# A change to a kernel

A Trainium2 kernel in Tile for eight cores. Each change is traced through the code before it is run; then its result is given, and at the end why.

## The inputs

From the reference program:

~~~python
kernel_name = 'mk_cond_seq_d2_seqx_r4_e12c2b'
~~~

The reference program's inputs, by name, type and shape, before any split over the cores:

~~~text
x: bfloat16 [8, 512, 288]
cond_1152: bfloat16 [8, 288]
L0_cond_W_qkv: bfloat16 [288, 864]
L0_cond_b_qkv: bfloat16 [864]
L0_cond_W_proj: bfloat16 [288, 288]
L0_cond_b_proj: bfloat16 [288]
L0_cond_W_fc1: bfloat16 [288, 1152]
L0_cond_b_fc1: bfloat16 [1152]
L0_cond_W_fc2: bfloat16 [1152, 288]
L0_cond_b_fc2: bfloat16 [288]
L0_cond_W_ada: bfloat16 [288, 1728]
L0_cond_b_ada: bfloat16 [1728]
L1_cond_ln1_w: bfloat16 [288]
L1_cond_ln1_b: bfloat16 [288]
L1_cond_wq: bfloat16 [288, 288]
L1_cond_wk: bfloat16 [288, 288]
L1_cond_wv: bfloat16 [288, 288]
L1_cond_wo: bfloat16 [288, 288]
L1_cond_wo_b: bfloat16 [288]
L1_cond_ln2_w: bfloat16 [288]
L1_cond_ln2_b: bfloat16 [288]
L1_cond_fc1_w: bfloat16 [288, 1152]
L1_cond_fc1_b: bfloat16 [1152]
L1_cond_fc2_w: bfloat16 [1152, 288]
L1_cond_fc2_b: bfloat16 [288]
L1_cond_ada_w: bfloat16 [288, 1728]
L1_cond_ada_b: bfloat16 [1728]
~~~

## The kernel

This version passes the check below.

~~~python
from concourse import mybir
from concourse.replica_groups import get_cc_xor_peer_info
F32 = mybir.dt.float32
F16 = mybir.dt.float16
BF16 = mybir.dt.bfloat16
ACT = mybir.ActivationFunctionType
ALU = mybir.AluOpType
AX = mybir.AxisListType
C, T, H, D, FF = 288, 512, 16, 18, 1152
CH = 96
RZ_MIN, RZ_MAX = 1e-30, 1e26
SHIFT = 127.0
def input_shard_spec():
    b = ("core_a", "core_b", "hbm")
    return {"x": (b, None, None), "cond_1152": (b, None)}
def kernel(tc, ins, outs):
    nc = tc.nc
    out = outs[0]
    with (
        tc.sbuf_pool(name="const", bufs=1) as cp,
        tc.sbuf_pool(name="work", bufs=1) as wk,
        tc.sbuf_pool(name="pbuf", bufs=3) as pbuf,
        tc.psum_pool(name="pst", bufs=2) as pst,
        tc.psum_pool(name="pss", bufs=1) as pss,
        tc.psum_pool(name="pso", bufs=1) as pso,
    ):
        U32 = mybir.dt.uint32
        x_in = cp.tile([128, 4, C], BF16, name="x_in")
        vrow = cp.tile([61, CH], BF16, name="vrow")
        xsrc = ins["x"][0].rearrange("(p t) c -> p t c", t=4)
        nc.scalar.dma_start(out=vrow[0:3, :], in_=ins["cond_1152"][0, :].rearrange("(j p) -> j p", p=CH))
        nc.scalar.dma_start(out=vrow[3:21, :], in_=ins["L0_cond_b_ada"][:].rearrange("(j p) -> j p", p=CH))
        nc.sync.dma_start(out=x_in[:], in_=xsrc)
        nc.scalar.preload_act_table_set("exp_and_others")
        psum_rr = dict(tags=("x", "s0", "s1"), i=0)
        def ptile(shape, dt, name):
            tag = psum_rr["tags"][psum_rr["i"] % len(psum_rr["tags"])]
            psum_rr["i"] += 1
            return pss.tile(shape, dt, name=name, tag=tag)
        names = [
            dict(wada="W_ada", bada="b_ada", wp="W_proj", bp="b_proj", w1="W_fc1", b1="b_fc1", w2="W_fc2", b2="b_fc2", eps=1e-6),
            dict(wada="ada_w", bada="ada_b", wp="wo", bp="wo_b", w1="fc1_w", b1="fc1_b", w2="fc2_w", b2="fc2_b", eps=1e-5),
        ]
        L = []
        for l in range(2):
            d = {k: (ins[f"L{l}_cond_{v}"] if k != "eps" else v) for k, v in names[l].items()}
            t = {}
            t["wada"] = cp.tile([CH + 1, 3, 6 * C], BF16, name=f"wada{l}")
            t["wqk"] = cp.tile([CH + 1, 2, 3, 4, 4, 32], BF16, name=f"wqk{l}")
            t["wqs"] = cp.tile([CH + 1, 3, 3 * C], BF16, name=f"wqs{l}")
            t["wv"] = t["wqs"][:, :, 2 * C:3 * C]
            t["wp"] = cp.tile([CH + 1, 3, C], BF16, name=f"wp{l}")
            t["w1"] = cp.tile([CH + 1, 3, FF], BF16, name=f"w1{l}")
            t["w2"] = cp.tile([128, 9, C], BF16, name=f"w2{l}")
            t["b2"] = cp.tile([128, C], BF16, name=f"b2{l}")
            L.append((d, t))
        def zero(eng, ap):
            eng.memset(ap.bitcast(U32), 0)
        id32 = cp.tile([128, 128], F32, name="id32")
        id16 = cp.tile([128, 128], F16, name="id16")
        idb = cp.tile([128, 128], BF16, name="idb")
        ones32 = cp.tile([128, 1], F32, name="ones32")
        mhalf = cp.tile([128, 2], F32, name="mhalf")
        dz = cp.tile([128, T], F16, name="dz")
        KM = cp.tile([128, 4, 4, T], F16, name="KM")
        csb = cp.tile([CH + 1, 3, 128], F16, name="csb")
        hTs = [wk.tile([CH + 1, 3, T], F16, name=f"hT{l}") for l in range(2)]
        h2T = wk.tile([CH + 1, 3, T], F16, name="h2T")
        OT = wk.tile([CH + 1, 3, T], F16, name="OT")
        Vs = [wk.tile([128, 4, H, D + 1], F16, name=f"V{l}") for l in range(2)]
        m_pad = wk.tile([128, 4, 4, 128], F16, name="m_pad")
        def km_zero(eng, g):
            zero(eng, KM[:, g, :, :].rearrange("p h t -> p (h t)"))
        def wqk_zero(eng, l, i):
            zero(eng, L[l][1]["wqk"][:, i].rearrange("p c g h d -> p (c g h d)"))
        def wqk_rows(eng, l):
            w = L[l][1]["wqk"]
            eng.memset(w[CH:CH + 1, 1, 2, :, :, 0:1], 1.0)
            if l == 0:
                eng.memset(w[CH:CH + 1, 0, 2, :, :, 0:1], -SHIFT)
        def ones_of(t_):
            nc.gpsimd.memset(t_[CH:CH + 1, 2, :], 1.0)
        zero(nc.gpsimd, id32[:])
        nc.gpsimd.affine_select(out=id32[:], in_=id32[:], compare_op=ALU.not_equal, fill=1.0, base=0, pattern=[[-1, 128]], channel_multiplier=1)
        wqk_zero(nc.gpsimd, 0, 1)
        ones_of(hTs[0])
        nc.gpsimd.memset(Vs[0][:, :, :, D:D + 1], 1.0)
        zero(nc.vector, dz[:])
        nc.vector.memset(ones32[:], 1.0)
        nc.vector.memset(mhalf[:], -0.5)
        km_zero(nc.vector, 0)
        nc.vector.tensor_copy(idb[:], id32[:])
        nc.vector.tensor_copy(id16[:], id32[:])
        def kx(c):
            return CH + 1 if c == 2 else CH
        def wsrc(ap):
            return ap[:, :].rearrange("(c p) n -> p c n", p=CH)
        def row(ap):
            return ap[:].rearrange("(o n) -> o n", o=1)
        def load_a(l):
            d, t = L[l]
            nc.sync.dma_start(out=t["wada"][0:CH, :, 0:2 * C], in_=wsrc(d["wada"])[:, :, 0:2 * C])
            if l == 0:
                nc.sync.dma_start(out=t["wqs"][CH:CH + 1, 2, :], in_=row(ins["L0_cond_b_qkv"]))
                nc.sync.dma_start(out=t["wqs"][0:CH, :, :], in_=wsrc(ins["L0_cond_W_qkv"]))
            else:
                for i, w in enumerate(("wq", "wk", "wv")):
                    nc.sync.dma_start(out=t["wqs"][0:CH, :, i * C:(i + 1) * C], in_=wsrc(ins["L1_cond_" + w]))
        def load_b(l):
            d, t = L[l]
            nc.sync.dma_start(out=t["wada"][0:CH, :, 2 * C:], in_=wsrc(d["wada"])[:, :, 2 * C:])
            nc.sync.dma_start(out=t["wada"][CH:CH + 1, 2, :], in_=row(d["bada"]))
            nc.sync.dma_start(out=t["wp"][0:CH, :, :], in_=wsrc(d["wp"]))
            nc.sync.dma_start(out=t["wp"][CH:CH + 1, 2, :], in_=row(d["bp"]))
            nc.sync.dma_start(out=t["w1"][0:CH, :, :], in_=wsrc(d["w1"]))
            nc.sync.dma_start(out=t["w1"][CH:CH + 1, 2, :], in_=row(d["b1"]))
            nc.sync.dma_start(out=t["w2"][:], in_=d["w2"][:, :].rearrange("(c p) n -> p c n", p=128))
            nc.sync.dma_start(out=t["b2"][:], in_=row(d["b2"]).broadcast_to([128, C]))
        load_a(0)
        load_b(0)
        rows = {"ada0": 3}
        r = 21
        for nm, key, n in (("L1_cond_ada_b", "ada1", 18), ("L1_cond_ln1_w", "ln1_w", 3), ("L1_cond_ln1_b", "ln1_b", 3),
                           ("L1_cond_ln2_w", "ln2_w", 3), ("L1_cond_ln2_b", "ln2_b", 3)):
            nc.sync.dma_start(out=vrow[r:r + n, :], in_=ins[nm][:].rearrange("(j p) -> j p", p=CH))
            rows[key] = r
            r += n
        load_a(1)
        load_b(1)
        def pad_w(l, i, c, copy):
            t = L[l][1]
            copy(t["wqk"][0:kx(c), i, c, :, :, 1:D + 1],
                 t["wqs"][0:kx(c), c, i * C:(i + 1) * C].rearrange("p (g h d) -> p g h d", g=4, h=4))
        vT = cp.tile([CH, 64], F32, name="vT")
        def vcols(a, b):
            ps = ptile([CH, 64], BF16, "vT_ps")
            nc.tensor.transpose(ps[:, 0:b], vrow[0:b, :], idb[0:b, 0:b])
            nc.vector.tensor_copy(vT[:, a:b], ps[:, a:b])
        ex = cp.tile([CH, 3], F32, name="ex")
        cs = cp.tile([CH, 3], F16, name="cs")
        def silu():
            nc.vector.tensor_scalar_add(ex[:], ex[:], 1.0)
            nc.vector.reciprocal(ex[:], ex[:])
            nc.vector.tensor_mul(cs[:], vT[:, 0:3], ex[:])
        ads = [cp.tile([CH, 18], F32, name=f"ad{l}") for l in range(2)]
        def ada_cols(l, part):
            d, t = L[l]
            a = 9 * part
            ps = ptile([CH, 6], F32, "adac")
            for j in range(6):
                for c in range(3):
                    nc.tensor.matmul(ps[:, j:j + 1], lhsT=t["wada"][0:CH, c, (a + j) * CH:(a + j + 1) * CH], rhs=cs[:, c:c + 1],
                                     start=(c == 0), stop=(c == 2))
            ad = ads[l]
            br = rows[f"ada{l}"]
            nc.vector.tensor_add(ad[:, a:a + 6], ps[:], vT[:, br + a:br + a + 6])
            nc.vector.tensor_scalar_add(ad[:, a + 3:a + 6], ad[:, a + 3:a + 6], 1.0)
            if l == 1:
                w, b = rows[f"ln{part + 1}_w"], rows[f"ln{part + 1}_b"]
                tmp = cp.tile([CH, 3], F32, name=f"lnb{part}")
                nc.vector.tensor_mul(tmp[:], ad[:, a + 3:a + 6], vT[:, b:b + 3])
                nc.vector.tensor_add(ad[:, a:a + 3], ad[:, a:a + 3], tmp[:])
                nc.vector.tensor_mul(ad[:, a + 3:a + 6], ad[:, a + 3:a + 6], vT[:, w:w + 3])
        def gate_rows(l, s):
            d, t = L[l]
            ps = ptile([128, C], F32, "gps")
            for c in range(3):
                nc.tensor.matmul(ps[:], lhsT=csb[0:kx(c), c, :], rhs=t["wada"][0:kx(c), c, s * C:(s + 1) * C], start=(c == 0), stop=(c == 2))
            g = t[f"g{s}"] = cp.tile([128, C], F32, name=f"g{s}_{l}")
            nc.vector.tensor_copy(g[:], ps[:])
        for l in range(2):
            L[l][1]["wpf"] = cp.tile([CH + 1, 3, C], F16, name=f"wpf{l}")
            L[l][1]["w2f"] = cp.tile([128, 9, C], F16, name=f"w2f{l}")
            L[l][1]["gb2"] = cp.tile([128, C], F32, name=f"gb2{l}")
        def fold_wp(l, eng):
            t = L[l][1]
            for c in range(3):
                eng.tensor_mul(t["wpf"][0:kx(c), c, :], t["wp"][0:kx(c), c, :], t["g2"][0:kx(c), :])
        def fold_w2(l, j0, j1, eng):
            t = L[l][1]
            for j in range(j0, j1):
                eng.tensor_mul(t["w2f"][:, j, :], t["w2"][:, j, :], t["g5"][:])
        def fold_b2(l, eng):
            t = L[l][1]
            eng.tensor_mul(t["gb2"][:], t["b2"][:], t["g5"][:])
        def cols(hh):
            return slice(hh * 256, hh * 256 + 256)
        sc_exp = float(D) ** -0.5
        misc = pso.tile([128, 512], F32, name="misc")
        mtv = misc[:, 320:448].bitcast(F16)
        def dummies(n):
            ps = ptile([128, T], F32, "dummy")
            for _ in range(n):
                nc.tensor.matmul(ps[:], lhsT=dz[:, 0:128], rhs=dz[:], start=True, stop=True)
        class LN:
            def __init__(self, x_t, l, part, dst, hh):
                self.x, self.l, self.a, self.dst, self.hh = x_t, l, 9 * part, dst, hh
                self.mv = wk.tile([128, 2, 2], F32, name="bnmv", bufs=2)
                self.rstd = wk.tile([128, 2], F32, name="rstd", bufs=2)
                self.ve = wk.tile([128, 2], F32, name="ve", bufs=2)
                self.xn = wk.tile([128, 2, C], F16, name="xn", bufs=2)
            def s1t(self, i):
                st = wk.tile([128, 6], F32, name="bnst", bufs=4)
                nc.vector.bn_stats(out=st[:], in_=self.x[:, 2 * self.hh + i, :])
                nc.vector.bn_aggr(out=self.mv[:, i, :], in_=st[:])
                nc.vector.tensor_scalar_add(self.ve[:, i:i + 1], self.mv[:, i, 1:2], L[self.l][0]["eps"])
            def pw(self, i0=0, i1=2):
                nc.gpsimd.tensor_tensor(out=self.rstd[:, i0:i1], in0=self.ve[:, i0:i1], in1=mhalf[:, i0:i1], op=ALU.pow)
            def s1(self):
                self.s1t(0)
                self.s1t(1)
                self.pw()
            def s2t(self, i):
                nc.vector.tensor_scalar(out=self.xn[:, i, :], in0=self.x[:, 2 * self.hh + i, :], scalar1=self.mv[:, i, 0:1],
                                        scalar2=self.rstd[:, i:i + 1], op0=ALU.subtract, op1=ALU.mult)
            def s2(self):
                self.s2t(0)
                self.s2t(1)
            def s3t(self, i, act):
                ad, a, dst = ads[self.l], self.a, self.dst
                tp = ptile([CH, 3, 128], F16, "tp")
                c0 = self.hh * 256 + i * 128
                for c in range(3):
                    nc.tensor.transpose(tp[:, c, :], self.xn[:, i, c * CH:(c + 1) * CH], id16[:])
                for c in range(3):
                    if act:
                        nc.scalar.activation(dst[0:CH, c, c0:c0 + 128], tp[:, c, :], ACT.Identity,
                                             bias=ad[:, a + c:a + c + 1], scale=ad[:, a + 3 + c:a + 4 + c])
                    else:
                        nc.vector.tensor_scalar(out=dst[0:CH, c, c0:c0 + 128], in0=tp[:, c, :],
                                                scalar1=ad[:, a + 3 + c:a + 4 + c], scalar2=ad[:, a + c:a + c + 1], op0=ALU.mult, op1=ALU.add)
            def s3(self, act=(True, False)):
                self.s3t(0, act[0])
                self.s3t(1, act[1])
        rzs = wk.tile([128, 8, 2, 4, 1], F32, name="rzs")
        Ot = wk.tile([128, 4, C], F16, name="O")
        QKt = wk.tile([128, 4, 2, T], F16, name="QK")
        class Layer:
            def __init__(self, l, x_t):
                self.l, self.x = l, x_t
                self.t = L[l][1]
                self.QK = QKt
                self.V = Vs[l]
                self.O = Ot
                self.x1 = wk.tile([128, 4, C], F32, name=f"x1_{l}")
                self.x2 = wk.tile([128, 4, C], F32 if l == 0 else BF16, name=f"x2_{l}")
                self.hT = hTs[l]
                self.P = {}
                self.ops = {}
                self.u = {}
                self.x1g = {}
            def qk_proj(self, g, hh, act=True, dve_mask=False):
                w = self.t["wqk"]
                ps = ptile([128, 2, 256], F32, "qkp")
                for i in range(2):
                    for c in range(3):
                        nc.tensor.matmul(ps[:, i, :], lhsT=w[0:kx(c), i, c, g, :, :].rearrange("p a b -> p (a b)"),
                                         rhs=self.hT[0:kx(c), c, cols(hh)], start=(c == 0), stop=(c == 2))
                (nc.scalar.copy if act else nc.vector.tensor_copy)(self.QK[:, g, :, cols(hh)], ps[:])
                for h in range(4):
                    b = 32 * h
                    (nc.vector if dve_mask else nc.gpsimd).tensor_copy(KM[b:b + 32, g, h, cols(hh)], self.QK[b:b + 32, g, 1, cols(hh)])
            def qk_first(self, g, hh):
                w = self.t["wqk"]
                for i in (1, 0):
                    ps = ptile([128, 256], F32, "qkp1")
                    for c in range(3):
                        nc.tensor.matmul(ps[:], lhsT=w[0:kx(c), i, c, g, :, :].rearrange("p a b -> p (a b)"),
                                         rhs=self.hT[0:kx(c), c, cols(hh)], start=(c == 0), stop=(c == 2))
                    nc.scalar.copy(self.QK[:, g, i, cols(hh)], ps[:])
                    if i == 1:
                        for h in range(4):
                            b = 32 * h
                            nc.vector.tensor_copy(KM[b:b + 32, g, h, cols(hh)], self.QK[b:b + 32, g, 1, cols(hh)])
            def v_proj(self, t, act=True):
                ps = ptile([128, C], F32, "vp")
                for c in range(3):
                    nc.tensor.matmul(ps[:], lhsT=self.hT[0:kx(c), c, t * 128:(t + 1) * 128], rhs=self.t["wv"][0:kx(c), c, :],
                                     start=(c == 0), stop=(c == 2))
                (nc.scalar.copy if act else nc.vector.tensor_copy)(self.V[:, t, :, 0:D], ps[:].rearrange("p (h d) -> p h d", h=H))
            def max_unit(self, g, t, h):
                s = pss.tile([128, T], F32, name="s", tag=f"s{h % 2}")
                b = 32 * h
                nc.tensor.matmul(s[:], lhsT=self.QK[:, g, 0, t * 128:(t + 1) * 128], rhs=KM[:, g, h, :],
                                 start=True, stop=True)
                nc.vector.tensor_reduce(out=m_pad[:, t, g, b:b + 1], in_=s[:], axis=AX.X, op=ALU.max, negate=True)
            def max_apply_t(self, n):
                g, hh = n % 4, n // 4
                for i in range(2):
                    nc.tensor.transpose(mtv[:, i * 128:(i + 1) * 128], m_pad[:, 2 * hh + i, g, :], id16[:])
            def max_apply(self, n):
                g, hh = n % 4, n // 4
                nc.vector.tensor_add(self.QK[:, g, 0, cols(hh)], mtv[:], self.QK[:, g, 0, cols(hh)])
            def maxes(self, n):
                g, hh = n % 4, n // 4
                return [(lambda t=t, h=h: self.max_unit(g, t, h)) for t in (2 * hh, 2 * hh + 1) for h in range(4)]
            def exp_unit(self, n, pr, kk):
                g, hh = n % 4, n // 4
                if kk == 0:
                    self.P[n, pr] = pbuf.tile([128, 2, 4, 256], BF16, name="P")
                P = self.P[n, pr]
                st = pst.tile([128, 2, T], F32, name="st", tag="st")
                for j in range(2):
                    for k2 in range(2):
                        kt = 2 * kk + k2
                        nc.tensor.matmul(st[:, j, k2 * 256:(k2 + 1) * 256], lhsT=KM[:, g, 2 * pr + j, kt * 128:(kt + 1) * 128],
                                         rhs=self.QK[:, g, 0, cols(hh)], start=True, stop=True)
                nc.scalar.activation(P[:, :, 2 * kk:2 * kk + 2, :].rearrange("p a b c -> p a (b c)"), st[:], ACT.Exp, scale=sc_exp)
            def opsv(self, n):
                c0 = (n % 2) * 160
                return misc[:, c0:c0 + 152].rearrange("p (i h d) -> p i h d", i=2, h=4)
            def av(self, n, pr, half=None):
                g = n % 4
                ops = self.opsv(n)
                P = self.P[n, pr]
                for j in (0, 1) if half is None else (half,):
                    h = 2 * pr + j
                    for i in range(2):
                        for kt in range(4):
                            nc.tensor.matmul(ops[:, i, h, :], lhsT=P[:, j, kt, i * 128:(i + 1) * 128],
                                             rhs=self.V[:, kt, 4 * g + h, :], start=(kt == 0), stop=(kt == 3))
            def norm(self, n):
                g, hh = n % 4, n // 4
                ops = self.opsv(n)
                rz = rzs[:, n, :, :, :]
                nc.vector.reciprocal(rz, ops[:, :, :, D:D + 1])
                nc.vector.tensor_mul(self.O[:, 2 * hh:2 * hh + 2, g * 72:(g + 1) * 72].rearrange("p t (h d) -> p t h d", h=4),
                                     ops[:, :, :, 0:D], rz.broadcast_to([128, 2, 4, D]))
            def stream(self):
                ev = []
                for n in range(8):
                    p = 8 * n
                    ev += [(p + j, f) for j, f in enumerate(self.maxes(n))]
                    ev.append((p + 9.2, lambda n=n: self.max_apply_t(n)))
                    ev.append((p + 9.21, lambda n=n: self.max_apply(n)))
                    for pr in range(2):
                        for kk in range(2):
                            ev.append((p + 11.1 + 4 * pr + 2 * kk, lambda n=n, pr=pr, kk=kk: self.exp_unit(n, pr, kk)))
                        for j in range(2):
                            ev.append((p + 16.1 + 4 * pr + 2 * j, lambda n=n, pr=pr, j=j: self.av(n, pr, j)))
                    ev.append((p + 23.6, lambda n=n: self.norm(n)))
                return ev
            def stream0(self):
                ev = []
                for n in range(8):
                    for pr in range(2):
                        for kk in range(2):
                            k = 2 * kk + pr if n == 0 else 2 * pr + kk
                            ev.append((4 * n + k, lambda n=n, pr=pr, kk=kk: self.exp_unit(n, pr, kk)))
                        ev.append((4 * n + (pr + 4.2 if n == 0 else 2 * pr + 3.2), lambda n=n, pr=pr: self.av(n, pr)))
                    ev.append((4 * n + 6.2, lambda n=n: self.norm(n)))
                return ev
            def op1(self, hh, act=(True, False)):
                for i in range(2):
                    t = 2 * hh + i
                    tp = ptile([CH, 3, 128], F16, "otp")
                    for c in range(3):
                        nc.tensor.transpose(tp[:, c, :], self.O[:, t, c * CH:(c + 1) * CH], id16[:])
                    (nc.scalar.copy if act[i] else nc.vector.tensor_copy)(OT[0:CH, :, t * 128:(t + 1) * 128], tp[:])
            def op2(self, hh, tiles=(0, 1)):
                for i in tiles:
                    t = 2 * hh + i
                    pp = ptile([128, C], F32, "pp")
                    for c in range(3):
                        nc.tensor.matmul(pp[:], lhsT=OT[0:kx(c), c, t * 128:(t + 1) * 128], rhs=self.t["wpf"][0:kx(c), c, :],
                                         start=(c == 0), stop=(c == 2))
                    nc.vector.tensor_add(self.x1[:, t, :], pp[:], self.x[:, t, :])
            def f0(self, hh):
                if hh not in self.u:
                    self.u[hh] = wk.tile([128, 9, 256], F16, name="u", bufs=2)
                    self.x1g[hh] = wk.tile([128, 2, C], F32, name="x1g", bufs=2)
                x1g = self.x1g[hh]
                for i in range(2):
                    nc.gpsimd.tensor_add(x1g[:, i, :], self.x1[:, 2 * hh + i, :], self.t["gb2"][:])
            def f1m(self, hh, j0, i):
                if i == 0:
                    self.fp = pst.tile([128, 4, 256], F32, name="fp", tag="st")
                for c in range(3):
                    nc.tensor.matmul(self.fp[:, i, :], lhsT=self.t["w1"][0:kx(c), c, (j0 + i) * 128:(j0 + i + 1) * 128],
                                     rhs=h2T[0:kx(c), c, cols(hh)], start=(c == 0), stop=(c == 2))
            def f1g(self, hh, j0):
                n = min(4, 9 - j0)
                nc.scalar.activation(self.u[hh][:, j0:j0 + n, :], self.fp[:, 0:n, :], ACT.Gelu_apprx_tanh if self.l == 0 else ACT.Gelu)
            def f1(self, hh, j0):
                for i in range(min(4, 9 - j0)):
                    self.f1m(hh, j0, i)
                self.f1g(hh, j0)
            def f2(self, hh, i):
                pp = ptile([128, C], F32, "fp2")
                for j in range(9):
                    nc.tensor.matmul(pp[:], lhsT=self.u[hh][:, j, i * 128:(i + 1) * 128], rhs=self.t["w2f"][:, j, :],
                                     start=(j == 0), stop=(j == 8))
                nc.vector.tensor_add(self.x2[:, 2 * hh + i, :], pp[:], self.x1g[hh][:, i, :])
        l0 = Layer(0, x_in)
        l1 = Layer(1, l0.x2)
        def csb_fill():
            nc.vector.memset(csb[CH:CH + 1, 2, :], 1.0)
            for c in range(3):
                nc.vector.tensor_copy(csb[0:CH, c, :], cs[:, c:c + 1].broadcast_to([CH, 128]))
        def emit(ev):
            for _, f in sorted(ev, key=lambda e: e[0]):
                f()
        def exact_l0():
            for hh in range(2):
                for g in range(4):
                    l0.qk_proj(g, hh)
            for n in range(8):
                for f in l0.maxes(n):
                    f()
                l0.max_apply_t(n)
                l0.max_apply(n)
                for pr in range(2):
                    l0.exp_unit(n, pr, 0)
                    l0.exp_unit(n, pr, 1)
                    l0.av(n, pr)
                l0.norm(n)
            for hh in range(2):
                l0.op1(hh)
                l0.op2(hh)
            ln = LN(l0.x1, 0, 1, h2T, 0)
            ln.s1()
            ln.s2()
            ln.s3()
            l0.f0(0)
            for j0 in (0, 4, 8):
                l0.f1(0, j0)
        lnA = {}
        def half_a1(ly, p, st):
            def mk():
                lnA[ly.l] = LN(ly.x1, ly.l, 1, h2T, 0)
                lnA[ly.l].s1()
            return [(p, lambda: ly.op1(0, (ly.l == 1, ly.l == 1))), (p + st, lambda: ly.op2(0)), (p + 2 * st, mk), (p + 3.4 * st, lambda: lnA[ly.l].s2()),
                    (p + 3.9 * st, lambda: lnA[ly.l].s3((ly.l == 1, ly.l == 1))), (p + 3.5 * st, lambda: ly.f0(0))]
        def half_a2(ly, p, st):
            ev = []
            for j in range(9):
                ev.append((p + st * j / 2, lambda j=j: ly.f1m(0, j - j % 4, j % 4)))
                if j in (3, 7, 8):
                    ev.append((p + st * (j / 2 + 0.1), lambda j=j: ly.f1g(0, j - j % 4)))
            ev += [(p + 9.2 * st, lambda: ly.f2(0, 0)), (p + 11.2 * st, lambda: ly.f2(0, 1))]
            return ev
        def qkv_fill(ly):
            return [(8.4, lambda: ly.v_proj(0)), (9.4, lambda: ly.v_proj(1)), (10.4, lambda: ly.v_proj(2)), (11.4, lambda: ly.v_proj(3)),
                    (3.4, lambda: ly.qk_proj(2, 0)), (5.4, lambda: ly.qk_proj(2, 1)),
                    (12.4, lambda: ly.qk_proj(3, 0)), (14.4, lambda: ly.qk_proj(3, 1))]
        def half_b(ly, fill):
            def gap(k):
                for f in fill.get(k, ()):
                    f()
            gap(0)
            ly.op1(1)
            gap(1)
            ln = LN(ly.x1, ly.l, 1, h2T, 1)
            for i in range(2):
                ly.op2(1, (i,))
                gap(2 + i)
                ln.s1t(i)
            ln.pw()
            gap(4)
            ln.s2()
            ln.s3()
            ly.f0(1)
            gap(5)
            for j0 in (0, 4, 8):
                ly.f1(1, j0)
                gap(6 + j0)
            ly.f2(1, 0)
            gap(15)
            ly.f2(1, 1)
            gap(16)
        every = cp.tile([128, 8, 4 * C], BF16, name="every")
        outv = out[:, :, :].rearrange("r (p t) c -> p r (t c)", t=4)
        def deliver(cc, k):
            t0, t1 = ((0, 2), (2, 3), (3, 4))[k]
            part = slice(t0 * C, t1 * C)
            src = l1.x2[:, t0:t1, :].rearrange("p t c -> p (t c)")
            total = 0
            for r in range(1, 8):
                total += get_cc_xor_peer_info(r, r).peer_dma_mask.bit_count()
            for arm in tc.SwitchCoreId([ET.Pool, ET.SP], n=128):
                rank = arm.logical % 8
                if rank == 0:
                    if k == 0:
                        cc.wait_entry_barrier(synchronizes=[every[:]])
                    nc.sync.dma_start(out=outv[:, 0, part], in_=src)
                    cc.wait_inc(cc.sems[k], total, acquire=[every[:, 1:8, part]])
                    nc.sync.dma_start(out=outv[:, 1:8, part], in_=every[:, 1:8, part])
                else:
                    to = get_cc_xor_peer_info(arm.logical % 128, rank, node_id_4=arm.node_id_4)
                    cc.remote_dma(every[:, rank, part], src, remote_sem=cc.sems[k], pid=to.peer_pid, routing_id=to.peer_routing_id,
                                  dma_engine_mask=to.peer_dma_mask)
        ET = mybir.EngineType
        lns = [LN(x_in, 0, 0, hTs[0], hh) for hh in range(2)]
        wqk_zero(nc.vector, 0, 0)
        wqk_rows(nc.vector, 0)
        with tc.manual_schedule(engines={ET.PE, ET.Activation, ET.DVE, ET.Pool}):
            dummies(3)
            lns[0].s1t(0)
            vcols(0, 21)
            nc.scalar.activation(ex[:], vT[:, 0:3], ACT.Exp, scale=-1.0)
            dummies(3)
            lns[0].s1t(1)
            silu()
            lns[0].pw()
            lns[1].s1t(0)
            lns[1].s1t(1)
            lns[1].pw()
            ada_cols(0, 0)
            lns[0].s2()
            lns[1].s2()
            for c in range(3):
                pad_w(0, 0, c, nc.scalar.copy)
            for c in range(3):
                pad_w(0, 1, c, nc.gpsimd.tensor_copy)
            dummies(2)
            lns[0].s3()
            lns[1].s3()
            l0.qk_proj(0, 0, act=False, dve_mask=True)
            for g in range(1, 4):
                km_zero(nc.gpsimd, g)
            psum_rr["tags"] = ("x",)
            psum_rr["tags"] = ("x", "s0", "s1")
            P_, D_ = nc.gpsimd, nc.vector
            def pads1(i):
                for c in range(3):
                    pad_w(1, i, c, P_.tensor_copy)
            ev = [(p, (lambda g=g, hh=hh: l0.qk_proj(g, hh, act=False)))
                  for p, g, hh in ((1.6, 1, 0), (2.4, 1, 1), (4.4, 2, 0), (5.4, 2, 1), (7.4, 3, 0), (8.4, 3, 1))]
            ev += [(p, (lambda t=t: l0.v_proj(t, act=False))) for p, t in ((2.6, 0), (3.3, 1), (3.5, 2), (3.7, 3))]
            ev += [(0.5, lambda: l0.qk_proj(0, 1, act=False, dve_mask=True))]
            ev += [(9.4, csb_fill), (10.4, lambda: gate_rows(0, 2)), (10.5, lambda: fold_wp(0, P_)),
                   (11.4, lambda: gate_rows(0, 5)), (11.5, lambda: fold_w2(0, 0, 4, P_)), (11.6, lambda: fold_w2(0, 4, 9, D_)),
                   (11.7, lambda: fold_b2(0, P_)), (12.4, lambda: ada_cols(0, 1)),
                   (13.1, lambda: (ones_of(h2T), ones_of(OT), ones_of(hTs[1]), zero(P_, L[1][1]["wqs"][CH:CH + 1, 2, :]),
                                   P_.memset(Vs[1][:, :, :, D:D + 1], 1.0), wqk_zero(P_, 1, 0), wqk_zero(P_, 1, 1), wqk_rows(P_, 1),
                                   pads1(0), pads1(1), zero(P_, m_pad[:].rearrange("p a b c -> p (a b c)")))),
                   (14.4, lambda: vcols(21, 51)), (15.4, lambda: ada_cols(1, 0)), (16.4, lambda: ada_cols(1, 1)),
                   (17.4, lambda: gate_rows(1, 2)), (17.5, lambda: fold_wp(1, P_)), (18.4, lambda: gate_rows(1, 5)),
                   (18.5, lambda: fold_w2(1, 0, 3, P_)), (18.6, lambda: fold_w2(1, 3, 9, D_)), (18.7, lambda: fold_b2(1, P_))]
            emit(l0.stream0() + half_a1(l0, 23.3, 1.5) + ev)
            psum_rr["tags"] = ("x", "s0", "s1")
            flag = wk.tile([1, 1], mybir.dt.int32, name="flag")
            def check_sums():
                lim = wk.tile([128, 2], F32, name="lim")
                rv = rzs[:].rearrange("p a b c d -> p (a b c d)")
                nc.vector.tensor_reduce(out=lim[:, 0:1], in_=rv, axis=AX.X, op=ALU.min)
                nc.vector.tensor_reduce(out=lim[:, 1:2], in_=rv, axis=AX.X, op=ALU.max)
                bad = wk.tile([128, 2], F32, name="bad")
                nc.vector.tensor_scalar(out=bad[:, 0:1], in0=lim[:, 0:1], scalar1=RZ_MIN, scalar2=None, op0=ALU.is_lt)
                nc.vector.tensor_scalar(out=bad[:, 1:2], in0=lim[:, 1:2], scalar1=RZ_MAX, scalar2=None, op0=ALU.is_gt)
                ps = ptile([1, 2], F32, "cnt")
                nc.tensor.matmul(ps[:], lhsT=ones32[:], rhs=bad[:], start=True, stop=True)
                nc.vector.tensor_reduce(out=flag[:], in_=ps[:], axis=AX.X, op=ALU.max)
            def branch():
                cnt = nc.values_load(flag[0:1, 0:1], min_val=0, max_val=256)
                with tc.If(cnt > 0):
                    exact_l0()
            def f1a(ly, j0, j1):
                for j in range(j0, j1):
                    ly.f1m(0, j - j % 4, j % 4)
                    if j in (3, 7, 8):
                        ly.f1g(0, j - j % 4)
            nA, nB = (LN(l0.x2, 1, 0, hTs[1], hh) for hh in range(2))
            half_b(l0, {0: [check_sums, lambda: f1a(l0, 0, 2)], 1: [lambda: f1a(l0, 2, 4)],
                        3: [lambda: f1a(l0, 4, 9), branch], 4: [lambda: l0.f2(0, 0)],
                        5: [lambda: l0.f2(0, 1), lambda: nA.s1t(0)],
                        6: [lambda: (nA.s1t(1), nA.pw())], 10: [nA.s2],
                        14: [lambda: nA.s3((False, False))],
                        15: [lambda: (nB.s1t(0), nB.pw(0, 1))],
                        16: [lambda: (nB.s2t(0), l1.qk_proj(0, 0), nB.s3t(0, True), nB.s1t(1), nB.pw(1, 2), l1.qk_proj(1, 0),
                                      dummies(4), nB.s2t(1), nB.s3t(1, False), dummies(2))]})
            l1.qk_first(0, 1)
            dummies(2)
            psum_rr["tags"] = ("x",)
            with tc.collective(replica_groups=[list(range(8))], shared_outs=[every[:]], sems=3) as cc:
                ev = [(p, (lambda g=g, hh=hh: l1.qk_proj(g, hh)))
                      for p, g, hh in ((0.4, 1, 1), (2.4, 2, 0), (4.4, 2, 1), (12.4, 3, 0), (14.4, 3, 1))]
                ev += [(p, (lambda t=t: l1.v_proj(t))) for p, t in ((6.4, 0), (7.4, 1), (8.4, 2), (10.4, 3))]
                emit(l1.stream() + ev + half_a1(l1, 48.4, 2))
                psum_rr["tags"] = ("x", "s0", "s1")
                half_b(l1, {0: [lambda: f1a(l1, 0, 2)], 1: [lambda: f1a(l1, 2, 4)], 3: [lambda: f1a(l1, 4, 9)],
                            4: [lambda: l1.f2(0, 0)], 5: [lambda: l1.f2(0, 1), lambda: deliver(cc, 0)], 15: [lambda: deliver(cc, 1)]})
                deliver(cc, 2)
~~~

## The check

Each version is built for the chip and then run in the instruction-level simulator with its race detector on. The run must end, and the outputs must be finite and agree with the reference within bounds. A version can fail by a data race, a semaphore race, a deadlock, NaN or inf, wrong values, a read of memory that it has not written, or a refusal by the build. The simulator fills memory that was never written with NaN and refuses most reads of bytes that still belong to an earlier tile. Tile gives a tile its slot at its first write; tiles of one tag take their slots in the order in which the code first writes them, while other ready work may be reordered; a deadlock over slots is found when the kernel is built.

## Change 1, to the kernel above

~~~diff
--- before.py
+++ after.py
@@ -197,15 +197,14 @@
                 self.x, self.l, self.a, self.dst, self.hh = x_t, l, 9 * part, dst, hh
                 self.mv = wk.tile([128, 2, 2], F32, name="bnmv", bufs=2)
                 self.rstd = wk.tile([128, 2], F32, name="rstd", bufs=2)
-                self.ve = wk.tile([128, 2], F32, name="ve", bufs=2)
                 self.xn = wk.tile([128, 2, C], F16, name="xn", bufs=2)
             def s1t(self, i):
                 st = wk.tile([128, 6], F32, name="bnst", bufs=4)
                 nc.vector.bn_stats(out=st[:], in_=self.x[:, 2 * self.hh + i, :])
                 nc.vector.bn_aggr(out=self.mv[:, i, :], in_=st[:])
-                nc.vector.tensor_scalar_add(self.ve[:, i:i + 1], self.mv[:, i, 1:2], L[self.l][0]["eps"])
             def pw(self, i0=0, i1=2):
-                nc.gpsimd.tensor_tensor(out=self.rstd[:, i0:i1], in0=self.ve[:, i0:i1], in1=mhalf[:, i0:i1], op=ALU.pow)
+                nc.gpsimd.scalar_tensor_tensor(out=self.rstd[:, i0:i1], in0=self.mv[:, i0:i1, 1], scalar=L[self.l][0]["eps"], in1=mhalf[:, i0:i1],
+                                               op0=ALU.add, op1=ALU.pow)
             def s1(self):
                 self.s1t(0)
                 self.s1t(1)
@@ -424,7 +423,8 @@
             l0.f0(0)
             for j0 in (0, 4, 8):
                 l0.f1(0, j0)
-        lnA = {}
+            lnB[0].s1()
+        lnA, lnB = {}, {}
         def half_a1(ly, p, st):
             def mk():
                 lnA[ly.l] = LN(ly.x1, ly.l, 1, h2T, 0)
@@ -450,7 +450,7 @@
             gap(0)
             ly.op1(1)
             gap(1)
-            ln = LN(ly.x1, ly.l, 1, h2T, 1)
+            ln = lnB[ly.l] = LN(ly.x1, ly.l, 1, h2T, 1)
             for i in range(2):
                 ly.op2(1, (i,))
                 gap(2 + i)
@@ -458,16 +458,17 @@
             ln.pw()
             gap(4)
             ln.s2()
+            gap(5)
             ln.s3()
+            gap(6)
             ly.f0(1)
-            gap(5)
             for j0 in (0, 4, 8):
                 ly.f1(1, j0)
-                gap(6 + j0)
+                gap(7 + j0 // 4)
             ly.f2(1, 0)
-            gap(15)
+            gap(10)
             ly.f2(1, 1)
-            gap(16)
+            gap(11)
         every = cp.tile([128, 8, 4 * C], BF16, name="every")
         outv = out[:, :, :].rearrange("r (p t) c -> p r (t c)", t=4)
         def deliver(cc, k):
@@ -537,17 +538,19 @@
                    (14.4, lambda: vcols(21, 51)), (15.4, lambda: ada_cols(1, 0)), (16.4, lambda: ada_cols(1, 1)),
                    (17.4, lambda: gate_rows(1, 2)), (17.5, lambda: fold_wp(1, P_)), (18.4, lambda: gate_rows(1, 5)),
                    (18.5, lambda: fold_w2(1, 0, 3, P_)), (18.6, lambda: fold_w2(1, 3, 9, D_)), (18.7, lambda: fold_b2(1, P_))]
-            emit(l0.stream0() + half_a1(l0, 23.3, 1.5) + ev)
+            emit(l0.stream0() + half_a1(l0, 23.3, 1.5) + ev
+                 + [(31.1, lambda: nc.scalar.preload_act_table_set("gelu_apprx_tanh_and_others"))])
             psum_rr["tags"] = ("x", "s0", "s1")
             flag = wk.tile([1, 1], mybir.dt.int32, name="flag")
-            def check_sums():
-                lim = wk.tile([128, 2], F32, name="lim")
+            lim = wk.tile([128, 2], F32, name="lim")
+            bad = wk.tile([128, 2], F32, name="bad")
+            def check_rows():
                 rv = rzs[:].rearrange("p a b c d -> p (a b c d)")
                 nc.vector.tensor_reduce(out=lim[:, 0:1], in_=rv, axis=AX.X, op=ALU.min)
                 nc.vector.tensor_reduce(out=lim[:, 1:2], in_=rv, axis=AX.X, op=ALU.max)
-                bad = wk.tile([128, 2], F32, name="bad")
                 nc.vector.tensor_scalar(out=bad[:, 0:1], in0=lim[:, 0:1], scalar1=RZ_MIN, scalar2=None, op0=ALU.is_lt)
                 nc.vector.tensor_scalar(out=bad[:, 1:2], in0=lim[:, 1:2], scalar1=RZ_MAX, scalar2=None, op0=ALU.is_gt)
+            def check_all():
                 ps = ptile([1, 2], F32, "cnt")
                 nc.tensor.matmul(ps[:], lhsT=ones32[:], rhs=bad[:], start=True, stop=True)
                 nc.vector.tensor_reduce(out=flag[:], in_=ps[:], axis=AX.X, op=ALU.max)
@@ -560,24 +563,26 @@
                     ly.f1m(0, j - j % 4, j % 4)
                     if j in (3, 7, 8):
                         ly.f1g(0, j - j % 4)
+            def exp_set():
+                nc.scalar.preload_act_table_set("exp_and_others")
             nA, nB = (LN(l0.x2, 1, 0, hTs[1], hh) for hh in range(2))
-            half_b(l0, {0: [check_sums, lambda: f1a(l0, 0, 2)], 1: [lambda: f1a(l0, 2, 4)],
-                        3: [lambda: f1a(l0, 4, 9), branch], 4: [lambda: l0.f2(0, 0)],
-                        5: [lambda: l0.f2(0, 1), lambda: nA.s1t(0)],
-                        6: [lambda: (nA.s1t(1), nA.pw())], 10: [nA.s2],
-                        14: [lambda: nA.s3((False, False))],
-                        15: [lambda: (nB.s1t(0), nB.pw(0, 1))],
-                        16: [lambda: (nB.s2t(0), l1.qk_proj(0, 0), nB.s3t(0, True), nB.s1t(1), nB.pw(1, 2), l1.qk_proj(1, 0),
-                                      dummies(4), nB.s2t(1), nB.s3t(1, False), dummies(2))]})
+            half_b(l0, {0: [lambda: f1a(l0, 0, 2)], 1: [check_rows, lambda: f1a(l0, 2, 4)], 2: [check_all],
+                        3: [lambda: f1a(l0, 4, 9)], 4: [branch],
+                        6: [lambda: l0.f2(0, 0)], 7: [lambda: nA.s1t(0)],
+                        9: [exp_set, lambda: l0.f2(0, 1), lambda: (nA.s1t(1), nA.pw())],
+                        10: [nA.s2, lambda: (nB.s1t(0), nB.pw(0, 1))],
+                        11: [lambda: (nB.s2t(0), nB.s1t(1), nB.pw(1, 2), nA.s3((True, False)), nB.s3t(0, True), l1.qk_proj(0, 0),
+                                      nB.s2t(1), nB.s3t(1, False), dummies(2))]})
             l1.qk_first(0, 1)
             dummies(2)
             psum_rr["tags"] = ("x",)
             with tc.collective(replica_groups=[list(range(8))], shared_outs=[every[:]], sems=3) as cc:
                 ev = [(p, (lambda g=g, hh=hh: l1.qk_proj(g, hh)))
-                      for p, g, hh in ((0.4, 1, 1), (2.4, 2, 0), (4.4, 2, 1), (12.4, 3, 0), (14.4, 3, 1))]
+                      for p, g, hh in ((0.4, 1, 0), (1.4, 1, 1), (2.4, 2, 0), (4.4, 2, 1), (12.4, 3, 0), (14.4, 3, 1))]
                 ev += [(p, (lambda t=t: l1.v_proj(t))) for p, t in ((6.4, 0), (7.4, 1), (8.4, 2), (10.4, 3))]
-                emit(l1.stream() + ev + half_a1(l1, 48.4, 2))
+                emit(l1.stream() + ev + half_a1(l1, 48.4, 2)
+                     + [(73.2, lambda: nc.scalar.preload_act_table_set("gelu_and_others"))])
                 psum_rr["tags"] = ("x", "s0", "s1")
                 half_b(l1, {0: [lambda: f1a(l1, 0, 2)], 1: [lambda: f1a(l1, 2, 4)], 3: [lambda: f1a(l1, 4, 9)],
-                            4: [lambda: l1.f2(0, 0)], 5: [lambda: l1.f2(0, 1), lambda: deliver(cc, 0)], 15: [lambda: deliver(cc, 1)]})
+                            5: [lambda: l1.f2(0, 0)], 6: [lambda: l1.f2(0, 1), lambda: deliver(cc, 0)], 10: [lambda: deliver(cc, 1)]})
                 deliver(cc, 2)
~~~

### Trace

1. Hunks in order.
- LN: tile `ve` and its `tensor_scalar_add` go. `pw` becomes one Pool `scalar_tensor_tensor` reading `mv[:, i0:i1, 1]`, eps and `mhalf`.
- `exact_l0` gains `lnB[0].s1()`; `lnB` is a dict filled in `half_b`.
- `half_b`: gaps renumbered; 5 sits between `s2` and `s3`, 6 before `f0(1)`, then 7, 8, 9, 10, 11.
- A preload of the gelu-tanh set at 31.1 in the layer 0 emission.
- `check_sums` splits into `check_rows` and `check_all`; `lim` and `bad` are created outside.
- New fill for layer 0: `branch` moves from gap 3 to 4, an exp preload lands in gap 9, `nA`/`nB` are reordered, `qk_proj(1,0)` moves.
- Layer 1: `qk_proj(1,0)` at 0.4, a gelu preload at 73.2, gaps 5, 6, 10.

2. Is the new `pw` operand right? `mv` is [128,2,2] F32; index 1 on the last axis is the variance. `mv[:, 0:2, 1]` is [128,2] with a step of two elements, matching `rstd[:, 0:2]` and `mhalf[:, 0:2]`. For `pw(0,1)` and `pw(1,2)` all three are [128,1]. The value is (var + eps)^-0.5, as before. All operands are SBUF F32, so the rule that GpSimd cannot touch PSUM is kept. Pool already ran `ALU.pow` with two tensor inputs; the new part is the opcode with an immediate. The Trainium skill does not say whether Pool carries this opcode; this remains as residual doubt. `ve` has no remaining reader, since `s1t` and `pw` were its only users.

3. Who writes the variance before each read? `s1t(i)` ends with `bn_aggr(out=self.mv[:, i, :])`. `lns[0]`: s1t(0), s1t(1), then pw. `nB`: s1t(0), pw(0,1) in gap 10, then s1t(1), pw(1,2) in gap 11. pw(0,1) reads only bytes 4 to 8 of `mv`; s1t(1) writes 8 to 16. These are tracked tiles, so DVE to Pool waits are generated. Every read has its writer first.

4. Are all gaps visited? `7 + j0 // 4` gives 7, 8, 9 for j0 = 0, 4, 8. Layer 0 uses 0,1,2,3,4,6,7,9,10,11; layer 1 uses 0,1,3,5,6,10. All are called, so no fill entry is dropped.

5. Layer 0, fill by fill. Gap 1 `check_rows` reads all of `rzs`; `norm(7)` at 34.2 was emitted in the earlier `emit`. It writes both columns of `bad`. Gap 2 `check_all` multiplies `bad` into a ptile and writes `flag`. Gap 4 `branch` loads `flag`. Order holds.

6. Does moving `branch` leave stale statistics? At gap 4, `lnB[0]` has run s1t(0), s1t(1), pw on the old x1. Inside the If, `op2` rewrites all four x1 rows, and `lnB[0].s1()` recomputes `mv` and `rstd`. `ln.s2()` follows the If and reads the fresh ones. `lnB[0]` is assigned right after gap 1, so the Python name exists. `u[0]` and `x1g[0]` are rewritten in the If by `f0(0)` and `f1`, and `f2(0,0)` at gap 6 and `f2(0,1)` at gap 9 come after. Those tile objects are reused because `hh` is already in `self.u`. In layer 0, rows 0 to 95 of h2T half 1 are written only by the later `ln.s3()`. The exact path is coherent.

7. Could two-buffer tags deadlock? First writes of `bnmv` up to nB: lns0, lns1, lnA0, lnB0, exact, nA, nB. exact needs lnA0 finished: its s2 ran in the emission. Before nA first writes at gap 7, lnB0 is finished: its last reader `s2` is just after gap 4. Before nB at gap 10, exact is finished too, inside the If. `rstd` has the same order: lnB0 pw before exact, nA in gap 9, nB in gap 10. `xn` up to nB: lns0, lns1, lnA0, exact, lnB0 (`ln.s2`), nA (gap 10), nB (gap 11). nB takes lnB0's slot, whose last reader `ln.s3()` preceded gap 6. nB.s2t(0) comes before `nA.s3`, but nA holds the other slot. No cycle appears.

8. PSUM tags. `f1a(l0,0,2)` and `f1a(l0,2,4)` share one `fp` tile in `st` (two buffers); j=3 triggers its gelu. Gap 3 does j 4 to 8 with gelu at 7 and 8, so nothing in `st` is open at the branch. Each ptile in `check_all`, `f2`, `s3t`, `qk_proj` is consumed in the same call, so one buffer per tag suffices. `qk_first` leaves none open before `max_unit` uses s0 and s1.

9. x2 readers: f2(0,0) gap 6 then nA.s1t(0) gap 7; f2(0,1) then nA.s1t(1), both gap 9 in list order; f2(1,0) precedes gap 10's nB.s1t(0); f2(1,1) precedes gap 11's nB.s1t(1). In gap 11 `nA.s3` fills hT columns 0 to 255 before `qk_proj(0,0)` reads them; nB.s3t(0) and (1) fill 256 to 511 before `qk_first(0,1)`. All before their readers.

10. `qk_proj(1,0)` at 0.4 with (1,1) at 1.4: group 1 is first read by `maxes(1)` at 8, and `exp_unit(1)` at 19.1. KM's off-diagonal zeros stay. Both were written earlier than required.

11. Table sets. The last layer 0 Exp sits at 4*7+3 = 31, so 31.1 follows it. Later ACT work is copies until Gelu_apprx_tanh. Inside the If, Exp runs with gelu active; the skill's ScalarE page says a function missing from the set gives wrong values without a fault, but that a compiler pass puts a load before each activation needing one. The passing code already ran Gelu with only exp preloaded, which needs such loads. The If body ends with gelu on both paths. Gap 9's exp preload follows `f1(1,8)`, the last gelu of layer 0; afterwards Identity and copy, which the page places in every set. Layer 1: the last Exp is at 56+17.1 = 73.1, so 73.2 follows. The string "gelu_apprx_tanh_and_others" is not spelled in full by the skill, though it names such a set separately; the check on it lies in unseen lines.

12. Deliveries. Gap 6 sends rows 0 and 1 after f2(0,0) in gap 5 and f2(0,1) in the same gap. Gap 10 sends row 2 after f2(1,0); the last sends row 3. The three semaphores and their increments are unchanged.

13. Weighing: the riskiest new access is `lnB[0].s1()` rewriting statistics in the If; it closes by `ln.s2()` standing after `gap(4)`. Left over are two builder doubts, the Pool opcode and the set name. No fault was followed to a failure, so a pass is the forecast.

Verdict before the run: it passes the check (chance of passing: 83 in 100).

### Result

The version was refused by the build.

~~~text
ValueError: I-240: Engine Pool is invalid for TensorScalarPtr instruction. Must be DVE. A scalar_tensor_tensor runs only on the Vector engine (DVE), and the compiler refuses the program. Use nc.vector.scalar_tensor_tensor
~~~

## Trying a fix

The message says that Pool cannot run the TensorScalarPtr instruction into which a `scalar_tensor_tensor` is built; only DVE can. The one such call is `nc.gpsimd.scalar_tensor_tensor` in `LN.pw`, which the change put in place of a Pool `tensor_tensor` after removing the vector add into `ve`. Step 2 left this open as a doubt and did not decide it. A repair has to supply (variance + eps)^-0.5 in `rstd`; this one is to do so without `ve`, in forms that Pool runs. The message's vector form would put a `pow` on DVE, which no printed line shows; the `tensor_tensor` with `ALU.pow` already passed on Pool. So Pool adds eps into `rstd` and then raises `rstd` in place. No other printed line uses the refused form on Pool.

~~~diff
--- before.py
+++ after.py
@@ -204,6 +204,6 @@
                 nc.vector.bn_aggr(out=self.mv[:, i, :], in_=st[:])
             def pw(self, i0=0, i1=2):
-                nc.gpsimd.scalar_tensor_tensor(out=self.rstd[:, i0:i1], in0=self.mv[:, i0:i1, 1], scalar=L[self.l][0]["eps"], in1=mhalf[:, i0:i1],
-                                               op0=ALU.add, op1=ALU.pow)
+                nc.gpsimd.tensor_scalar_add(self.rstd[:, i0:i1], self.mv[:, i0:i1, 1], L[self.l][0]["eps"])
+                nc.gpsimd.tensor_tensor(out=self.rstd[:, i0:i1], in0=self.rstd[:, i0:i1], in1=mhalf[:, i0:i1], op=ALU.pow)
             def s1(self):
                 self.s1t(0)
~~~

The refused instruction is gone, and the `pow` has the form that passed before. The add writes `rstd` before the `pow` reads the same columns and partitions, and Tile tracks that pair. The slot order of `rstd` is unchanged and no tile is added. The risks are Pool's acceptance of the immediate add over the two-element step of `mv`, and a second refusal that the first one hid, such as the name of a preloaded table set. Chance of passing: 82 in 100.

The patched version passed the check.

The run confirms that the build takes Pool's `tensor_scalar_add` over the stepped variance and the in-place `pow`, and that the outputs agree; it was not run on a chip. The patch cures the fault: the refused instruction is gone, and `ve` stays removed. It gives up the single fused Pool instruction. The eps addition could instead go back to DVE in `s1t`, with `ve` restored.

## Why change 1 failed

The deciding rule, that a `scalar_tensor_tensor` is legal only on DVE, comes from the build's message. It ties an instruction kind to an engine, so shapes, strides, dtype and order play no part. Before the change these lines were protected by the split: DVE added eps into `ve` with `tensor_scalar_add`, and Pool ran only the two-tensor `tensor_tensor`.

The trace in hindsight. Step 2 stood on the deciding line and let it go. It wrote: "Pool already ran `ALU.pow` with two tensor inputs; the new part is the opcode with an immediate." The first half vouches for `tensor_tensor`, another instruction, so it says nothing about the new one. Step 13 repeated the open question as one of "two builder doubts" and forecast a pass.

The printed code offered a warning: before the change the only compute methods called on Pool, through `nc.gpsimd` or a name for it, are `memset`, `affine_select`, `tensor_copy`, `tensor_tensor`, `tensor_add` and `tensor_mul`. The form with two operations, `tensor_scalar` with `op0` and `op1`, appears only on `nc.vector`. That alone does not prove the rule: the patched version's `tensor_scalar_add` was new on Pool too, and it passed. It did make the fused line a greater risk than `lnB[0].s1()`, which step 13 named as the riskiest although step 6 had settled its order.

The other doubt, the name "gelu_apprx_tanh_and_others", is no fault: the patched version keeps that preload.

To carry over. When a change fuses two operations into another instruction on the same engine, check that the engine accepts that instruction; the engine having run the same ALU operation through `tensor_tensor` is no evidence. A `scalar_tensor_tensor` on Pool is refused: it must be on DVE.
